# A change to a kernel

A Trainium2 kernel in raw Bass. Each change is traced through the code before it is run; then its result is given, and at the end why.

## The reference

~~~python
import numpy as np
import jax
import jax.numpy as jnp
def _softmax(x, axis=-1):
    return jax.nn.softmax(x, axis=axis)
def _gelu(x):
    return jax.nn.gelu(x, approximate=True)
def _silu(x):
    return jax.nn.silu(x)
def _sigmoid(x):
    return jax.nn.sigmoid(x)
def _layernorm(x, axis=-1, eps=1e-05):
    m = jnp.mean(x, axis=axis, keepdims=True)
    v = jnp.var(x, axis=axis, keepdims=True)
    return (x - m) / jnp.sqrt(v + eps)
def _scatter_add(tgt, idx, src, axis=0):
    return tgt.at[idx].add(src)
def _segment_sum(src, seg, n):
    return jax.ops.segment_sum(src, seg, n)
kernel_name = 'mk_adj_preln_d1_adj_r2_a017d9'
def setup_inputs(seed: int=0):
    np.random.seed(seed)
    _w = jnp.asarray
    def _rec_inputs():
        import jax
        import jax.numpy as jnp
        _gk = jax.random.key(seed)
        x = -0.0002928 + 1 * jax.random.normal(jax.random.fold_in(_gk, 1), (8192, 256), jnp.float32)
        _w = (1.0 + jnp.arange(8192, dtype=jnp.float32)) ** (-0.5)
        _w = _w / _w.mean()
        _pij = jnp.clip(0.000244141 * _w[:, None] * _w[None, :], 0.0, 1.0)
        _a = jax.random.uniform(jax.random.fold_in(_gk, 2), (8192, 8192)) < _pij
        _a = jnp.logical_or(_a, jnp.eye(8192, dtype=bool))
        _af = _a.astype(jnp.float32)
        _af = _af * jax.random.uniform(jax.random.fold_in(_gk, 3), (8192, 8192), jnp.float32, 0.05, 1)
        adj = _af
        return (x, adj)
    x, adj = _rec_inputs()
    def _L0_gnn_setup():
        import jax, jax.numpy as jnp
        import numpy as np
        EPS = 1e-08
        key = jax.random.key(seed)
        k1, k2, k3, k4 = jax.random.split(key, 4)
        N, IN, OUT = (4096, 256, 256)
        x = jax.random.normal(k1, (N, IN), dtype=jnp.float32)
        adj = jax.random.uniform(k2, (N, N), dtype=jnp.float32)
        W = jax.random.normal(k3, (OUT, IN), dtype=jnp.float32) * (1.0 / np.sqrt(IN))
        b = jax.random.normal(k4, (OUT,), dtype=jnp.float32) * 0.01
        return {'x': x, 'adj': adj, 'W': W, 'b': b}
    _L0_gnn_all = _L0_gnn_setup()
    _L0_gnn_in = {k: v for k, v in _L0_gnn_all.items() if k in ('W', 'b')}
    del _L0_gnn_all
    return {'x': x, 'adj': adj, 'L0_gnn_W': _L0_gnn_in['W'], 'L0_gnn_b': _L0_gnn_in['b']}
def reference(x, adj, L0_gnn_W, L0_gnn_b):
    import jax
    import jax.numpy as jnp
    def _L0_gnn_ref(x, adj, W, b):
        import jax, jax.numpy as jnp
        import numpy as np
        EPS = 1e-08
        deg = adj.sum(axis=1)
        dis = (deg + EPS) ** (-0.5)
        a_norm = dis[:, None] * adj * dis[None, :]
        h = a_norm @ x
        return h @ W.T + b
    h = jnp.maximum(_layernorm(x, axis=-1), 0.0)
    x = x + _L0_gnn_ref(h, adj, L0_gnn_W, L0_gnn_b)
    return x
_drawn_inputs = setup_inputs
def setup_inputs(seed=0):
    import zlib
    import numpy as np
    out = dict(_drawn_inputs(seed))
    spreads = {}
    factors = {'L0_gnn_b': 7.393}
    for name, (base, spread) in spreads.items():
        noise = np.random.default_rng([zlib.crc32(name.encode()), seed]).standard_normal(out[name].shape)
        drawn = base * np.exp(spread * noise) if base else spread * noise
        out[name] = jnp.asarray(drawn.astype(out[name].dtype))
    for name, factor in factors.items():
        out[name] = (out[name] * factor).astype(out[name].dtype)
    return out
~~~

## The kernel

This version passes the check below.

~~~python
from contextlib import ExitStack
import concourse.bass as bass
from concourse import mybir
F32 = mybir.dt.float32
F32R = mybir.dt.float32r
ALU = mybir.AluOpType
ACT = mybir.ActivationFunctionType
AX_X = mybir.AxisListType.X
LN_EPS = 1e-5
DEG_EPS = 1e-8
def gnn_block_kernel(nc, x, adj, W, b, out, part_dram):
    N, FD = x.shape
    T = 128
    B = 32
    Q = T // B
    S = 4
    V = 2
    UC = 1024
    RUN = UC // Q
    M = UC // T
    NC = N // UC
    HC = 2
    G = S * HC
    NQ = N // (S * T)
    QP = NQ // NC
    FH = FD // T
    ONES = 2
    E = 3
    L_UNITS = QP * NC * (NC - 1) // 2 + QP * E
    UNITS = QP * NC * NC
    L_TURNS = NQ
    E_TURN = QP * (E - 1)
    assert QP == 2 and FH == 2 and NC == 8 and M == HC * 4 and NC // 2 == E + 1
    FIRST_M = NC
    D_UNITS = NC + QP * NC * (NC - 1) // 2
    def counted(eng, name, start):
        reg = eng.alloc_register(name)
        eng.reg_mov(reg, start)
        return reg
    adj_rows = adj.rearrange("(r p) c -> p r c", p=T)
    adj_blocks = adj.rearrange("(r i) (c a l) -> a i r c l", i=B, a=Q, l=RUN)
    x_rows = x.rearrange("(r p) f -> p r f", p=T)
    x_cols = x.rearrange("(c a m j) f -> c a j m f", a=Q, m=M, j=B)
    out_rows = out.rearrange("(r p) f -> p r f", p=T)
    with ExitStack() as ctx:
        def sb(name, shape, dt=F32):
            return ctx.enter_context(nc.sbuf_tensor(name, shape, dt))
        def pb(name, shape):
            return ctx.enter_context(nc.psum_tensor(name, shape, F32))
        def sem(name):
            return ctx.enter_context(nc.semaphore(name))
        hs = sb("hs", [T, NC * M, 2 * FD + ONES], F32R)
        mt = sb("mt", [T, S, UC])
        dt_ = sb("dt_", [T, S, UC])
        tt = sb("tt", [T, 2, UC])
        hi = sb("hi", [T, 4, 4 * T], F32R)
        lo = sb("lo", [T, 4, 4 * T], F32R)
        dsum = sb("dsum", [T, QP, S * NC])
        deg = sb("deg", [T, QP, S])
        z = sb("z", [T, Q, QP * S])
        nx = sb("nx", [T, M, FD])
        part = sb("part", [T, S, FD + ONES])
        b_bc = sb("b_bc", [T, FD])
        w_sb = sb("w_sb", [T, FH, FD])
        wT = sb("wT", [T, FH, FD])
        totT = sb("totT", [T, FH, T])
        ident = sb("ident", [T, T])
        same = sb("same", [T, T])
        zeros = sb("zeros", [T, T], F32R)
        stats = sb("stats", [T, M, 6])
        mv = sb("mv", [T, M, 2])
        vare = sb("vare", [T, M])
        rstd = sb("rstd", [T, M])
        dege = sb("dege", [T, QP * S])
        disq = sb("disq", [T, QP * S])
        mhalf = sb("mhalf", [T, QP * S])
        disx = sb("disx", [T, M])
        dis = sb("dis", [T, NQ * S])
        tot = dt_[:, 0, :].rearrange("p (s f) -> p s f", s=S)
        xb = [dt_[:, v, :].rearrange("p (s f) -> p s f", s=S) for v in (1, 3)]
        res = dt_[:, 2, :].rearrange("p (s f) -> p s f", s=S)
        acc = [pb(f"acc{s}", [T, 512]) for s in range(S)]
        fin_t = pb("fin_t", [T, 512])
        fin_o = pb("fin_o", [T, 512])
        dis_ps = pb("dis_ps", [T, 512])
        m_loaded = [sem(f"m_loaded{v}") for v in range(S // V)]
        p0_loaded = [sem(f"p0_loaded{s}") for s in range(S)]
        d_loaded = [sem(f"d_loaded{s}") for s in range(S)]
        tt_ready = sem("tt_ready")
        hi_ready = sem("hi_ready")
        lo_ready = sem("lo_ready")
        pieces_used = sem("pieces_used")
        p0_summed = sem("p0_summed")
        d_summed = sem("d_summed")
        quad_summed = sem("quad_summed")
        deg_ready = sem("deg_ready")
        dsum_clear = sem("dsum_clear")
        z_ready = sem("z_ready")
        spread_ready = sem("spread_ready")
        dege_ready = sem("dege_ready")
        disq_ready = sem("disq_ready")
        disx_ready = sem("disx_ready")
        dis_ready = sem("dis_ready")
        nx_loaded = sem("nx_loaded")
        stats_done = sem("stats_done")
        mv_done = sem("mv_done")
        vare_ready = sem("vare_ready")
        rstd_ready = sem("rstd_ready")
        nx_scaled = sem("nx_scaled")
        nx_ready = sem("nx_ready")
        hs_hi = sem("hs_hi")
        hs_ready = sem("hs_ready")
        acc_read = sem("acc_read")
        part_stored = sem("part_stored")
        tot_loaded = sem("tot_loaded")
        tot_used = sem("tot_used")
        totT_ready = sem("totT_ready")
        fin_ready = sem("fin_ready")
        xb_loaded = sem("xb_loaded")
        xb_ready = sem("xb_ready")
        res_ready = sem("res_ready")
        o_ready = sem("o_ready")
        o_stored = sem("o_stored")
        w_loaded = sem("w_loaded")
        b_loaded = sem("b_loaded")
        wT_psum = sem("wT_psum")
        wT_ready = sem("wT_ready")
        ident_ready = sem("ident_ready")
        same_ready = sem("same_ready")
        fills_ready = sem("fills_ready")
        SAME_STEPS = 2 * Q
        FILLS = 5
        block = ctx.enter_context(nc.Block())
        @block.sync
        def _(sp):
            def load_p0(R, c, t, s):
                if t > 0:
                    sp.wait_ge(p0_summed, (t - 1) * S + s + 1)
                sp.dma_start(mt[:, s, :], adj_rows[:, R * S + s, c * UC:(c + 1) * UC]).then_inc(p0_loaded[s], 16)
            def load_m(R, c, u1, v):
                src = [adj_blocks[a, :, bass.ds((R * S + v * V) * Q, V * Q), bass.ds(c, 1), :] for a in range(Q)]
                for a in range(Q):
                    sp.compute_val(src[a].offset * 4)
                if u1 is None:
                    sp.wait_ge(p0_summed, (FIRST_M - 1) * S + (v + 1) * V)
                else:
                    turned = sp.compute_val(u1 * S + (v + 1) * V)
                    sp.wait_ge(tt_ready, turned)
                for a in range(Q):
                    sp.dma_start(mt[a * B:(a + 1) * B, v * V:(v + 1) * V, :].rearrange("i s (b l) -> i (s b) l", b=Q),
                                 src[a].rearrange("i r c l -> i (r c) l")).then_inc(m_loaded[v], 16)
            def load_d(R, c, d1, s):
                src = adj_rows[:, bass.ds(R * S + s, 1), bass.ds(c * UC, UC)]
                sp.compute_val(src.offset * 4)
                if d1 is not None:
                    sp.wait_ge(d_summed, d1 * S + (s + 1))
                sp.dma_start(dt_[:, s:s + 1, :], src).then_inc(d_loaded[s], 16)
            def both(R, i, u1, d1, Rm=None, c=None):
                for v in range(S // V):
                    load_m(R if Rm is None else Rm, i if c is None else c, u1, v)
                    for s in range(v * V, (v + 1) * V):
                        load_d(R, NC - 1 - i, d1, s)
            u_reg = counted(sp, "sp_u", 0)
            d_reg = counted(sp, "sp_d", NC - 1)
            def loop_both(R, first, end):
                with sp.Fori(first, end) as i:
                    both(R, i, sp.snap(u_reg), sp.snap(d_reg))
                    sp.reg_add(u_reg, u_reg, 1)
                    sp.reg_add(d_reg, d_reg, 1)
            def loop_only_d(R, first, end):
                with sp.Fori(first, end) as i:
                    for s in range(S):
                        load_d(R, NC - 1 - i, sp.snap(d_reg), s)
                    sp.reg_add(d_reg, d_reg, 1)
            def loop_only_m(R, first, end):
                with sp.Fori(first, end) as c:
                    for v in range(S // V):
                        load_m(R, c, sp.snap(u_reg), v)
                    sp.reg_add(u_reg, u_reg, 1)
            for R in range(QP):
                for i in range(NC // 2):
                    t = R * (NC // 2) + i
                    for s in range(S):
                        load_d(R, NC - 1 - i, t - 1 if t > 0 else None, s)
                        load_p0(R, i, t, s)
            both(QP, 0, None, NC - 1)
            sp.reg_add(d_reg, d_reg, 1)
            loop_only_d(QP, 1, NC - 1)
            loop_both(QP + 1, 0, 1)
            loop_only_d(QP + 1, 1, NC - 1)
            with sp.Fori(0, QP) as h:
                loop_both(QP * 2 + h, 0, 2)
                loop_only_d(QP * 2 + h, 2, NC - 2)
            with sp.Fori(0, QP) as h:
                loop_both(E * QP + h, 0, E)
                with sp.Fori(0, NC - 2 * E) as c:
                    both(E * QP + h, c + E, sp.snap(u_reg), sp.snap(d_reg), Rm=h, c=c)
                    sp.reg_add(u_reg, u_reg, 1)
                    sp.reg_add(d_reg, d_reg, 1)
                loop_only_m(h, NC - 2 * E, E)
            with sp.Fori(0, QP) as h:
                loop_both(NC // 2 * QP + h, 0, NC // 2)
            with sp.Fori(NC // 2 + 1, NC) as P:
                with sp.Fori(0, QP) as h:
                    loop_both(P * QP + h, 0, NC - P)
                    loop_only_m(P * QP + h, NC - P, P)
            for v in range(S // V):
                load_m(0, E, L_UNITS - 1, v)
            sp.reg_mov(u_reg, L_UNITS)
            loop_only_m(0, E + 1, NC)
            loop_only_m(1, E, NC)
            with sp.Fori(1, NC) as P:
                with sp.Fori(0, QP) as h:
                    loop_only_m(P * QP + h, P, NC)
        @block.tensor
        def _(pe):
            def products(u, c, k, sums):
                s, half = k // HC, k % HC
                end = 2 * FD + (ONES if sums else 0)
                pe.wait_ge(lo_ready, u * G + (k + 1))
                for j in range(4):
                    tile = bass.ds(c * M + (half * 4 + j), 1)
                    for piece, cols in ((hi, (0, FD)), (hi, (FD, end)), (lo, (FD, end))):
                        last = pe.matmul(acc[s][:, 0:cols[1] - cols[0]], piece[:, k % 4, j * T:(j + 1) * T],
                                         hs[:, tile, cols[0]:cols[1]], start=False, stop=True, skip_group_check=True)
                last.then_inc(pieces_used, 1)
            def clear(turn, s):
                if not (isinstance(turn, int) and turn == 0):
                    pe.wait_ge(acc_read, (turn - 1) * S + (s + 1))
                pe.matmul(acc[s][:, 0:2], zeros[:, :], zeros[:, 0:2], start=True, stop=True, skip_group_check=True)
            def spread(P):
                pe.wait_ge(z_ready, (P + 1) * Q)
                pe.matmul(dis_ps[:, 0:QP * S * Q], same[:, :], z[:, :, :], start=True, stop=True
                          ).then_inc(spread_ready, 1)
            def turn_total(n, s):
                pe.wait_ge(acc_read, (n + L_TURNS) * S + (s + 1))
                for f in range(FH):
                    last = pe.transpose(fin_t[:, f * T:(f + 1) * T], tot[:, s, f * T:(f + 1) * T], ident[:, :])
                last.then_inc(tot_used, 1)
            def times_w(n, s):
                pe.wait_ge(totT_ready, n * S + (s + 1))
                for f in range(FH):
                    last = pe.matmul(fin_o[:, 0:FD], totT[:, f, :], wT[:, f, :], start=(f == 0), stop=(f == FH - 1))
                last.then_inc(fin_ready, 1)
            def unit(u, c, turn=None, finish=None, spreads=None, new_h=False, sums=False):
                if new_h:
                    pe.wait_ge(hs_ready, (c + 1) * M)
                for k in range(G):
                    if turn is not None and k % HC == 0:
                        clear(turn, k // HC)
                    products(u, c, k, sums)
                    if spreads is not None and k == 2:
                        spread(spreads)
                    if finish is not None:
                        if 2 <= k <= 5:
                            times_w(finish, k - 2)
                        if 1 <= k <= 4:
                            turn_total(finish, k - 1)
            pe.wait_ge(ident_ready, 2)
            pe.wait_ge(same_ready, SAME_STEPS)
            pe.wait_ge(fills_ready, FILLS)
            pe.wait_ge(w_loaded, 16)
            for f in range(FH):
                for o in range(FH):
                    last = pe.transpose(fin_t[:, (f * FH + o) * T:(f * FH + o + 1) * T],
                                        w_sb[:, o, f * T:(f + 1) * T], ident[:, :])
            last.then_inc(wT_psum, 1)
            pe.wait_ge(wT_ready, 1)
            spread(0)
            for h in range(QP):
                unit(h, 0, turn=h, new_h=True, sums=True)
            u_reg = counted(pe, "pe_u", QP)
            def next_unit(c, **kw):
                unit(pe.snap(u_reg), c, **kw)
                pe.reg_add(u_reg, u_reg, 1)
            def loop_units(first, end, **kw):
                with pe.Fori(first, end) as c:
                    next_unit(c, **kw)
            for h in range(QP):
                next_unit(0, turn=QP + h, spreads=1 if h == 0 else None, sums=True)
                next_unit(1, new_h=True, sums=True)
            for h in range(QP):
                next_unit(0, turn=E_TURN + 2 * h, spreads=E - 1 if h == 0 else None, sums=True)
                loop_units(1, E, new_h=True, sums=True)
                next_unit(0, turn=E_TURN + 2 * h + 1, sums=True)
                loop_units(1, E, sums=True)
            with pe.Fori(E + 1, NC) as P:
                for h in range(QP):
                    next_unit(0, turn=P * QP + h, spreads=P - 1 if h == 0 else None, sums=True)
                    loop_units(1, P, new_h=True, sums=True)
            unit(L_UNITS, E, turn=L_TURNS, spreads=NC - 1)
            pe.reg_mov(u_reg, L_UNITS + 1)
            loop_units(E + 1, NC, new_h=True)
            next_unit(E, turn=L_TURNS + 1, finish=0)
            loop_units(E + 1, NC)
            with pe.Fori(1, NC - 1) as P:
                for h in range(QP):
                    next_unit(P, turn=P * QP + (h + L_TURNS), finish=P * QP + (h - 1))
                    loop_units(P + 1, NC)
            for h in range(QP):
                R = NQ - QP + h
                unit(UNITS - QP + h, NC - 1, turn=L_TURNS + R, finish=R - 1)
            for s in range(S):
                turn_total(NQ - 1, s)
                times_w(NQ - 1, s)
        @block.scalar
        def _(act):
            def upper(u, k):
                g = u * G + k
                s, half = k // HC, k % HC
                if half == 0:
                    act.wait_ge(tt_ready, u * S + (s + 1))
                if not (isinstance(u, int) and u == 0 and k < 4):
                    act.wait_ge(pieces_used, g - 3)
                nc.scalar.activation(hi[:, k % 4, :], tt[:, s % 2, half * 4 * T:(half + 1) * 4 * T], ACT.Copy
                                     ).then_inc(hi_ready, 1)
            def sum_d(h, i, d, s):
                act.wait_ge(d_loaded[s], (d + 1) * 16)
                at = bass.ds(s * NC + (NC - 1) - i, 1)
                nc.scalar.activation(dt_[:, s, :], dt_[:, s, :], ACT.Copy, accum_out=dsum[:, h, at]
                                     ).then_inc(d_summed, 1)
            def relu(P):
                act.wait_ge(nx_scaled, (P + 1) * M)
                nc.scalar.activation(nx[:, :, :], nx[:, :, :], ACT.Relu).then_inc(nx_ready, 1)
            def hs_upper(P, m):
                if m == 0:
                    act.wait_ge(disx_ready, (P + 1) * Q)
                    act.wait_ge(nx_ready, P + 1)
                nc.scalar.activation(hs[:, bass.ds(P * M + m, 1), FD:2 * FD], nx[:, m:m + 1, :], ACT.Copy,
                                     scale=disx[:, m:m + 1]).then_inc(hs_hi, 1)
            def copy_total(n, s):
                act.wait_ge(tot_used, n * S + (s + 1))
                nc.scalar.activation(totT[:, :, :], fin_t[:, 0:FD], ACT.Copy).then_inc(totT_ready, 1)
            def scale_rows(n, s):
                act.wait_ge(fin_ready, n * S + (s + 1))
                if s == 0 and not (isinstance(n, int) and n == 0):
                    act.wait_ge(o_ready, n)
                nc.scalar.activation(res[:, s, :], fin_o[:, 0:FD], ACT.Copy, scale=dis[:, bass.ds(n * S + s, 1)]
                                     ).then_inc(res_ready, 1)
            def spill(turn, u, s, taken):
                if s == 0 and not (isinstance(turn, int) and turn == 0):
                    act.wait_ge(part_stored, turn * 16)
                    act.wait_ge(deg_ready, taken)
                act.wait_ge(pieces_used, u * G + HC * (s + 1))
                nc.scalar.activation(part[:, s, :], acc[s][:, 0:FD + ONES], ACT.Copy).then_inc(acc_read, 1)
            READ_AT = [0, 0, 2, 4]
            HS_AFTER = {6: (0, 1, 2), 7: range(3, M)}
            def unit(u, h=None, i=None, d=None, spills=None, taken=None, finish=None, builds=None,
                     norms=None):
                for k in range(G):
                    if spills is not None:
                        for s in range(S):
                            if READ_AT[s] == k:
                                spill(spills, u - 1, s, spills if taken is None else taken)
                    upper(u, k)
                    if builds is not None:
                        for m in HS_AFTER.get(k, ()):
                            hs_upper(builds, m)
                    if finish is not None and 3 <= k <= 6:
                        if k > 3:
                            scale_rows(finish, k - 4)
                        copy_total(finish, k - 3)
                    if finish is not None and k == 7:
                        scale_rows(finish, S - 1)
                    if k % HC == HC - 1:
                        s = k // HC
                        if d is not None:
                            sum_d(h, i, d, s)
                if norms is not None:
                    relu(norms)
            u_reg = counted(act, "act_u", QP)
            d_reg = counted(act, "act_d", NC)
            def next_both(h, i, u=None, **kw):
                unit(act.snap(u_reg) if u is None else u, h=h, i=i, d=act.snap(d_reg), **kw)
                if u is None:
                    act.reg_add(u_reg, u_reg, 1)
                act.reg_add(d_reg, d_reg, 1)
            def loop_both(h, first, end):
                with act.Fori(first, end) as i:
                    next_both(h, i)
            def loop_only_d(h, first, end):
                with act.Fori(first, end) as i:
                    for s in range(S):
                        sum_d(h, i, act.snap(d_reg), s)
                    act.reg_add(d_reg, d_reg, 1)
            def loop_only_m(first, end):
                with act.Fori(first, end) as _:
                    unit(act.snap(u_reg))
                    act.reg_add(u_reg, u_reg, 1)
            def sums_free(R):
                act.wait_ge(dsum_clear, R - 1)
            def start_quad(P, h):
                after_e = isinstance(P, int) and P == E + 1 and h == 0
                next_both(h, 0, spills=P * QP + (h - 1), taken=P * QP + (h - 1 - QP) + (1 if after_e else 0),
                          builds=P - 1 if h == 0 else None, norms=P if h == 1 else None)
            act.wait_ge(fills_ready, FILLS)
            for h in range(QP):
                for i in range(NC // 2):
                    for s in range(S):
                        sum_d(h, i, h * (NC // 2) + i, s)
                if h == 0:
                    relu(0)
                    act.wait_ge(wT_psum, 1)
                    nc.scalar.activation(wT[:, :, :], fin_t[:, :], ACT.Copy).then_inc(wT_ready, 1)
            for m in range(M):
                hs_upper(0, m)
            for h in range(QP):
                sums_free(QP + h)
                next_both(h, 0, u=h, spills=0 if h else None, norms=1 if h == 1 else None)
                loop_only_d(h, 1, NC - 1)
            for h in range(QP):
                sums_free(2 * QP + h)
                next_both(h, 0, spills=QP + h - 1, builds=1 if h == 0 else None, norms=2 if h == 1 else None)
                next_both(h, 1)
                loop_only_d(h, 2, NC - 2)
            for h in range(QP):
                sums_free(E * QP + h)
                next_both(h, 0, spills=E_TURN + 2 * h - 1, builds=E - 1 if h == 0 else None,
                          norms=E if h == 1 else None)
                loop_both(h, 1, E)
                next_both(h, E, spills=E_TURN + 2 * h, taken=E_TURN + h)
                next_both(h, E + 1)
                loop_only_m(2, E)
            P = NC // 2
            for h in range(QP):
                sums_free(P * QP + h)
                start_quad(P, h)
                loop_both(h, 1, P)
            with act.Fori(NC // 2 + 1, NC - 1) as P:
                for h in range(QP):
                    sums_free(P * QP + h)
                    start_quad(P, h)
                    loop_both(h, 1, NC - P)
                    loop_only_m(NC - P, P)
            P = NC - 1
            for h in range(QP):
                sums_free(P * QP + h)
                start_quad(P, h)
                loop_only_m(1, P)
            unit(L_UNITS, spills=L_TURNS - 1, taken=L_TURNS - 1 - QP, builds=NC - 1)
            act.reg_mov(u_reg, L_UNITS + 1)
            def next_unit(**kw):
                unit(act.snap(u_reg), **kw)
                act.reg_add(u_reg, u_reg, 1)
            loop_only_m(E + 1, NC)
            next_unit(finish=0)
            loop_only_m(E + 1, NC)
            with act.Fori(1, NC - 1) as P:
                for h in range(QP):
                    next_unit(finish=P * QP + (h - 1))
                    loop_only_m(P + 1, NC)
            for h in range(QP):
                unit(UNITS - QP + h, finish=NQ - QP + h - 1)
            for s in range(S):
                copy_total(NQ - 1, s)
                scale_rows(NQ - 1, s)
        @block.vector
        def _(dve):
            def turn_slot(u, s):
                if s % V == 0:
                    dve.wait_ge(m_loaded[s // V], (u + 1) * (16 * Q))
                nc.vector.transpose(tt[:, s % 2, :].rearrange("p (m b i) -> p b m i", m=M, b=Q),
                                    mt[:, s, :].rearrange("p (b m j) -> p b m j", b=Q, m=M)).then_inc(tt_ready, 1)
            def lower(u, k):
                s, half = k // HC, k % HC
                dve.wait_ge(hi_ready, u * G + (k + 1))
                nc.vector.tensor_tensor(lo[:, k % 4, :], tt[:, s % 2, half * 4 * T:(half + 1) * 4 * T],
                                        hi[:, k % 4, :].bitcast(F32), ALU.subtract).then_inc(lo_ready, 1)
            def add_sums(turn, R, h):
                dve.wait_ge(acc_read, (turn + 1) * S)
                dve.wait_ge(quad_summed, R + 1)
                nc.vector.tensor_tensor(deg[:, h, :], deg[:, h, :], part[:, :, FD], ALU.add).then_inc(deg_ready, 1)
            def full(n, u, s):
                dve.wait_ge(tot_loaded, (n + 1) * 16)
                dve.wait_ge(pieces_used, u * G + HC * (s + 1))
                nc.vector.tensor_tensor(tot[:, s, :], tot[:, s, :], acc[s][:, 0:FD], ALU.add).then_inc(acc_read, 1)
            def quad_sums(P, h, d):
                if not (isinstance(P, int) and P == 0):
                    dve.wait_ge(dege_ready, P)
                dve.wait_ge(d_summed, d * S)
                nc.vector.tensor_reduce(deg[:, h, :], dsum[:, h, :].rearrange("p (s c) -> p s c", c=NC),
                                        AX_X, ALU.add).then_inc(quad_summed, 1)
                dve.wait_ge(quad_summed, P * QP + (h + 1))
                nc.vector.memset(dsum[:, h, :], 0.0).then_inc(dsum_clear, 1)
            def deg_eps(P):
                if isinstance(P, int) and P == 0:
                    dve.wait_ge(quad_summed, QP)
                else:
                    dve.wait_ge(deg_ready, P * QP)
                nc.vector.tensor_scalar(dege[:, :], deg[:, :, :].rearrange("p h s -> p (h s)"), DEG_EPS, None, ALU.add
                                        ).then_inc(dege_ready, 1)
            def fill_z(P):
                if not (isinstance(P, int) and P == 0):
                    dve.wait_ge(spread_ready, P)
                dve.wait_ge(disq_ready, P + 1)
                for b_ in range(Q):
                    p = slice(b_ * B, (b_ + 1) * B)
                    nc.vector.tensor_copy(z[p, b_, :], disq[p, :]).then_inc(z_ready, 1)
                nc.vector.tensor_copy(dis[:, bass.ds(P * (QP * S), QP * S)], disq[:, :]).then_inc(dis_ready, 1)
            def x_stats(P, ms):
                for m in ms:
                    if m == 0:
                        dve.wait_ge(nx_loaded, (P + 1) * (16 * Q))
                    nc.vector.bn_stats(stats[:, m, :], nx[:, m, :]).then_inc(stats_done, 1)
            def x_aggr(P):
                for m in range(M):
                    nc.vector.bn_aggr(mv[:, m, :], stats[:, m, :]).then_inc(mv_done, 1)
            def x_var(P):
                dve.wait_ge(mv_done, (P + 1) * M)
                nc.vector.tensor_scalar(vare[:, :], mv[:, :, 1], LN_EPS, None, ALU.add).then_inc(vare_ready, 1)
            def x_scale(P, ms):
                for m in ms:
                    if m == 0:
                        dve.wait_ge(rstd_ready, P + 1)
                    nc.vector.tensor_scalar(nx[:, m, :], nx[:, m, :], mv[:, m, 0:1], rstd[:, m:m + 1],
                                            ALU.subtract, ALU.mult).then_inc(nx_scaled, 1)
            def place_dis(P):
                dve.wait_ge(spread_ready, P + 1)
                for a in range(Q):
                    p = slice(a * B, (a + 1) * B)
                    nc.vector.tensor_copy(disx[p, :].rearrange("p (r b) -> p r b", b=Q),
                                          dis_ps[p, 0:Q * QP * S].rearrange("p (b r) -> p r b", b=Q)
                                          [:, a * HC:(a + 1) * HC, :]).then_inc(disx_ready, 1)
            def hs_lower(P, ms):
                for m in ms:
                    dve.wait_ge(hs_hi, P * M + (m + 1))
                    tile = bass.ds(P * M + m, 1)
                    nc.vector.scalar_tensor_tensor(out=hs[:, tile, 0:FD], in0=nx[:, m:m + 1, :],
                                                   scalar=disx[:, m:m + 1], in1=hs[:, tile, FD:2 * FD].bitcast(F32),
                                                   op0=ALU.mult, op1=ALU.subtract).then_inc(hs_ready, 1)
            READ_AT = [0, 1, 2, 4]
            HS_AFTER = {6: (0, 1, 2), 7: range(3, M)}
            def unit(u, h=None, spills=None, R=None, finish=None, builds=None, norms=None, ends=False):
                for k in range(G):
                    if k in READ_AT:
                        s = READ_AT.index(k)
                        if finish is not None:
                            full(finish, u - 1, s)
                    if norms is not None and k == 2:
                        dve.wait_ge(stats_done, (norms + 1) * M)
                    if spills is not None and k == 4:
                        add_sums(spills, R, h)
                    if builds is not None:
                        if k == 4:
                            deg_eps(builds)
                        if k == 5:
                            fill_z(builds)
                        if k == 6:
                            place_dis(builds)
                    lower(u, k)
                    if norms is not None and 5 <= k <= 6:
                        x_scale(norms, range((k - 5) * M // 2, (k - 4) * M // 2))
                    if k % HC == 0 and not (ends and k + HC == G):
                        if not (isinstance(u, int) and u == 0 and k == 0):
                            dve.wait_ge(lo_ready, u * G + k)
                        turn_slot(u, k // HC + 1) if k + HC < G else turn_slot(u + 1, 0)
                    if norms is not None:
                        if k < 2:
                            x_stats(norms, range(k * M // 2, (k + 1) * M // 2))
                        if k == 2:
                            x_aggr(norms)
                        if k == 3:
                            x_var(norms)
                    if builds is not None:
                        hs_lower(builds, HS_AFTER.get(k, ()))
            u_reg = counted(dve, "dve_u", QP)
            d_reg = counted(dve, "dve_d", NC + QP * sum(NC - P for P in range(1, NC // 2 + 1)))
            def next_unit(**kw):
                unit(dve.snap(u_reg), **kw)
                dve.reg_add(u_reg, u_reg, 1)
            def loop_units(first, end):
                with dve.Fori(first, end) as _:
                    next_unit()
            dve.wait_ge(fills_ready, FILLS)
            for h in range(QP):
                for i in range(NC // 2):
                    for s in range(S):
                        t = h * (NC // 2) + i
                        dve.wait_ge(p0_loaded[s], (t + 1) * 16)
                        nc.vector.tensor_reduce(dsum[:, h, s * NC + i:s * NC + i + 1], mt[:, s, :], AX_X, ALU.add
                                                ).then_inc(p0_summed, 1)
                if h == 0:
                    x_stats(0, range(M))
                    dve.wait_ge(stats_done, M)
                    x_aggr(0)
                    x_var(0)
                    x_scale(0, range(M))
                dve.wait_ge(p0_summed, (h + 1) * (NC // 2) * S)
                quad_sums(0, h, (h + 1) * (NC // 2))
            deg_eps(0)
            fill_z(0)
            place_dis(0)
            hs_lower(0, range(M))
            turn_slot(0, 0)
            for h in range(QP):
                unit(h, h=0, spills=0 if h else None, R=QP, norms=1 if h else None)
                quad_sums(1, h, NC + (NC - 1) * (h + 1))
            for h in range(QP):
                next_unit(h=1 - h, spills=QP + h - 1, R=2 * QP + h - 1, builds=1 if h == 0 else None,
                          norms=2 if h == 1 else None)
                next_unit()
                quad_sums(2, h, NC + QP * (NC - 1) + (h + 1) * (NC - 2))
            for h in range(QP):
                if h == 0:
                    next_unit(h=1, spills=E_TURN - 1, R=E * QP - 1, builds=E - 1)
                else:
                    next_unit(norms=E)
                loop_units(1, E)
                next_unit()
                loop_units(1, E)
                quad_sums(E, h, NC + QP * (NC - 1 + NC - 2) + (h + 1) * (NC - E))
                add_sums(E_TURN + 2 * h, E * QP + h, h)
            first = NC // 2
            for h in range(QP):
                next_unit(builds=E) if h == 0 else next_unit(h=0, spills=first * QP, R=first * QP, norms=first)
                loop_units(1, first)
                quad_sums(first, h, NC + QP * (NC - 1 + NC - 2 + NC - E) + (h + 1) * (NC - first))
            with dve.Fori(first + 1, NC) as P:
                for h in range(QP):
                    next_unit(h=1 - h, spills=P * QP + (h - 1), R=P * QP + (h - 1), builds=P - 1 if h == 0 else None,
                              norms=P if h == 1 else None)
                    loop_units(1, P)
                    with dve.Fori(P, NC) as i:
                        dve.reg_add(d_reg, d_reg, 1)
                    quad_sums(P, h, dve.snap(d_reg))
            unit(L_UNITS, h=1, spills=L_TURNS - 1, R=NQ - 1, builds=NC - 1)
            dve.reg_mov(u_reg, L_UNITS + 1)
            loop_units(E + 1, NC)
            dve.wait_ge(dis_ready, NC)
            next_unit(finish=0)
            loop_units(E + 1, NC)
            with dve.Fori(1, NC - 1) as P:
                for h in range(QP):
                    next_unit(finish=P * QP + (h - 1))
                    loop_units(P + 1, NC)
            for h in range(QP):
                unit(UNITS - QP + h, finish=NQ - QP + h - 1, ends=(h == QP - 1))
            for s in range(S):
                full(NQ - 1, UNITS - 1, s)
        @block.gpsimd
        def _(pool):
            def load_nx(P):
                if not (isinstance(P, int) and P == 0):
                    pool.wait_ge(hs_ready, P * M)
                for a in range(Q):
                    pool.dma_start(nx[a * B:(a + 1) * B, :, :],
                                   x_cols[bass.ds(P, 1), a].rearrange("c j m f -> (c j) m f")
                                   ).then_inc(nx_loaded, 16)
            def power_var(P):
                pool.wait_ge(vare_ready, P + 1)
                nc.gpsimd.tensor_tensor(rstd[:, :], vare[:, :], mhalf[:, 0:M], ALU.pow).then_inc(rstd_ready, 1)
            def power_deg(P):
                pool.wait_ge(dege_ready, P + 1)
                nc.gpsimd.tensor_tensor(disq[:, :], dege[:, :], mhalf[:, :], ALU.pow).then_inc(disq_ready, 1)
            def store_part(turn, R):
                pool.wait_ge(acc_read, turn * S + S)
                pool.dma_start(part_dram[:, bass.ds(R * S, S), :], part[:, :, 0:FD]).then_inc(part_stored, 16)
            def load_tot(n):
                if not (isinstance(n, int) and n == 0):
                    pool.wait_ge(tot_used, n * S)
                pool.dma_start(tot, part_dram[:, bass.ds(n * S, S), :]).then_inc(tot_loaded, 16)
            def load_xb(n, v):
                if not (isinstance(n, int) and n < 2):
                    pool.wait_ge(o_stored, (n - 1) * 16)
                pool.dma_start(xb[v], x_rows[:, bass.ds(n * S, S), :]).then_inc(xb_loaded, 16)
            def add_bias(n, v):
                pool.wait_ge(xb_loaded, (n + 1) * 16)
                bias = b_bc[:, :].rearrange("p (s f) -> p s f", s=1).to_broadcast([T, S, FD])
                nc.gpsimd.tensor_tensor(xb[v], xb[v], bias, ALU.add).then_inc(xb_ready, 1)
            def output(n, v):
                pool.wait_ge(xb_ready, n + 1)
                pool.wait_ge(res_ready, n * S + S)
                nc.gpsimd.tensor_tensor(xb[v], xb[v], res, ALU.add).then_inc(o_ready, 1)
                pool.wait_ge(o_ready, n + 1)
                if isinstance(n, int):
                    rows = n * S
                else:
                    pool.reg_add(out_reg, out_reg, S)
                    rows = pool.snap(out_reg, min_val=S, max_val=(NQ - 2) * S)
                pool.dma_start(out_rows[:, bass.ds(rows, S), :], xb[v]).then_inc(o_stored, 16)
            load_nx(0)
            pool.dma_start(w_sb[:, :, :], W.rearrange("(q p) f -> p q f", p=T)).then_inc(w_loaded, 16)
            pool.dma_start(b_bc[:, :], b.partition_broadcast(T)).then_inc(b_loaded, 16)
            nc.gpsimd.memset(z[:, :, :], 0.0).then_inc(fills_ready, 1)
            nc.gpsimd.memset(hs[:, :, 2 * FD:2 * FD + ONES].bitcast(F32), 1.0).then_inc(fills_ready, 1)
            nc.gpsimd.memset(dsum[:, :, :], 0.0).then_inc(fills_ready, 1)
            nc.gpsimd.memset(mhalf[:, :], -0.5).then_inc(fills_ready, 1)
            nc.gpsimd.memset(zeros[:, :].bitcast(F32), 0.0).then_inc(fills_ready, 1)
            nc.gpsimd.memset(ident[:, :], 0.0).then_inc(ident_ready, 1)
            nc.gpsimd.memset(same[:, :], 0.0).then_inc(same_ready, 1)
            pool.wait_ge(ident_ready, 1)
            nc.gpsimd.affine_select(out=ident[:, :], in_=ident[:, :], compare_op=ALU.not_equal, fill=1.0, base=0,
                                    pattern=[[-1, T]], channel_multiplier=1).then_inc(ident_ready, 1)
            for n, off in enumerate(range(-(Q - 1), Q)):
                pool.wait_ge(same_ready, n + 1)
                nc.gpsimd.affine_select(out=same[:, :], in_=same[:, :], compare_op=ALU.not_equal, fill=1.0,
                                        base=off * B, pattern=[[-1, T]], channel_multiplier=1
                                        ).then_inc(same_ready, 1)
            pool.wait_ge(fills_ready, FILLS)
            power_var(0)
            power_deg(0)
            load_nx(1)
            power_var(1)
            store_part(0, QP)
            power_deg(1)
            store_part(1, QP + 1)
            load_nx(2)
            power_var(2)
            store_part(2, QP + 2)
            power_deg(E - 1)
            store_part(E_TURN - 1, E * QP - 1)
            load_nx(E)
            store_part(E_TURN, E * QP)
            power_var(E)
            store_part(E_TURN + 1, 0)
            store_part(E_TURN + 2, E * QP + 1)
            power_deg(E)
            store_part(E_TURN + 3, 1)
            load_nx(E + 1)
            power_var(E + 1)
            store_part(E_TURN + 4, (E + 1) * QP)
            with pool.Fori(E + 2, NC) as P:
                power_deg(P - 1)
                store_part(P * QP - 1, P * QP - 1)
                load_nx(P)
                power_var(P)
                store_part(P * QP, P * QP)
            power_deg(NC - 1)
            store_part(NQ - 1, NQ - 1)
            pool.wait_ge(part_stored, 16 * L_TURNS)
            pool.wait_ge(b_loaded, 16)
            pool.wait_ge(d_summed, D_UNITS * S)
            load_tot(0)
            load_xb(0, 0)
            add_bias(0, 0)
            load_tot(1)
            load_xb(1, 1)
            output(0, 0)
            add_bias(1, 1)
            out_reg = counted(pool, "pool_out", 0)
            with pool.Fori(1, NQ // 2) as w:
                for v in range(2):
                    load_tot(w * 2 + v)
                    load_xb(w * 2 + v, v)
                    output(w * 2 + (v - 1), 1 - v)
                    add_bias(w * 2 + v, v)
            output(NQ - 1, 1)
            pool.wait_ge(o_stored, 16 * NQ)
_INS = ["x", "adj", "L0_gnn_W", "L0_gnn_b"]
def kernel(**inputs):
    import numpy as _np
    import concourse.bacc as _bacc
    from concourse import mybir as _mybir
    from concourse.bass_utils import run_bass_kernel_spmd as _run
    nc = _bacc.Bacc("TRN2", target_bir_lowering=False, num_devices=1)
    arrays, args = {}, []
    for name in _INS:
        a = _np.ascontiguousarray(inputs[name])
        arrays[f"in_{name}_dram"] = a
        args.append(nc.dram_tensor(f"in_{name}_dram", a.shape, _mybir.dt.from_np(a.dtype), kind="ExternalInput").ap())
    shape = inputs["x"].shape
    out = nc.dram_tensor("out_0_dram", shape, _mybir.dt.float32, kind="ExternalOutput").ap()
    part = nc.dram_tensor("part_dram", (128, shape[0] // 128, shape[1]), _mybir.dt.float32, kind="Internal").ap()
    gnn_block_kernel(nc, *args, out, part)
    r = _run(nc, [arrays], core_ids=[0])
    return r.results[0]["out_0_dram"]
~~~

## The check

Each version is built for the chip and then run in the instruction-level simulator with its race detector on. The run must end, and the outputs must be finite and agree with the reference within bounds. A version can fail by a data race, a semaphore race, a deadlock, NaN or inf, wrong values, a read of memory that it has not written, or a refusal by the build. The simulator fills memory that was never written with NaN and refuses most reads of bytes that still belong to an earlier tile.

## Change 1, to the kernel above

~~~diff
--- before.py
+++ after.py
@@ -71,6 +71,7 @@
         mv = sb("mv", [T, M, 2])
         vare = sb("vare", [T, M])
         rstd = sb("rstd", [T, M])
+        shift = sb("shift", [T, M])
         dege = sb("dege", [T, QP * S])
         disq = sb("disq", [T, QP * S])
         mhalf = sb("mhalf", [T, QP * S])
@@ -106,7 +107,7 @@
         mv_done = sem("mv_done")
         vare_ready = sem("vare_ready")
         rstd_ready = sem("rstd_ready")
-        nx_scaled = sem("nx_scaled")
+        shift_ready = sem("shift_ready")
         nx_ready = sem("nx_ready")
         hs_hi = sem("hs_hi")
         hs_ready = sem("hs_ready")
@@ -319,9 +320,12 @@
                 at = bass.ds(s * NC + (NC - 1) - i, 1)
                 nc.scalar.activation(dt_[:, s, :], dt_[:, s, :], ACT.Copy, accum_out=dsum[:, h, at]
                                      ).then_inc(d_summed, 1)
-            def relu(P):
-                act.wait_ge(nx_scaled, (P + 1) * M)
-                nc.scalar.activation(nx[:, :, :], nx[:, :, :], ACT.Relu).then_inc(nx_ready, 1)
+            def normalise(P):
+                act.wait_ge(shift_ready, P + 1)
+                for m in range(M):
+                    last = nc.scalar.activation(nx[:, m, :], nx[:, m, :], ACT.Relu, bias=shift[:, m:m + 1],
+                                                scale=rstd[:, m:m + 1])
+                last.then_inc(nx_ready, 1)
             def hs_upper(P, m):
                 if m == 0:
                     act.wait_ge(disx_ready, (P + 1) * Q)
@@ -367,7 +371,7 @@
                         if d is not None:
                             sum_d(h, i, d, s)
                 if norms is not None:
-                    relu(norms)
+                    normalise(norms)
             u_reg = counted(act, "act_u", QP)
             d_reg = counted(act, "act_d", NC)
             def next_both(h, i, u=None, **kw):
@@ -399,7 +403,7 @@
                     for s in range(S):
                         sum_d(h, i, h * (NC // 2) + i, s)
                 if h == 0:
-                    relu(0)
+                    normalise(0)
                     act.wait_ge(wT_psum, 1)
                     nc.scalar.activation(wT[:, :, :], fin_t[:, :], ACT.Copy).then_inc(wT_ready, 1)
             for m in range(M):
@@ -508,12 +512,10 @@
             def x_var(P):
                 dve.wait_ge(mv_done, (P + 1) * M)
                 nc.vector.tensor_scalar(vare[:, :], mv[:, :, 1], LN_EPS, None, ALU.add).then_inc(vare_ready, 1)
-            def x_scale(P, ms):
-                for m in ms:
-                    if m == 0:
-                        dve.wait_ge(rstd_ready, P + 1)
-                    nc.vector.tensor_scalar(nx[:, m, :], nx[:, m, :], mv[:, m, 0:1], rstd[:, m:m + 1],
-                                            ALU.subtract, ALU.mult).then_inc(nx_scaled, 1)
+            def x_shift(P):
+                dve.wait_ge(rstd_ready, P + 1)
+                nc.vector.scalar_tensor_tensor(out=shift[:, :], in0=mv[:, :, 0], scalar=-1.0, in1=rstd[:, :],
+                                               op0=ALU.mult, op1=ALU.mult).then_inc(shift_ready, 1)
             def place_dis(P):
                 dve.wait_ge(spread_ready, P + 1)
                 for a in range(Q):
@@ -536,7 +538,7 @@
                         s = READ_AT.index(k)
                         if finish is not None:
                             full(finish, u - 1, s)
-                    if norms is not None and k == 2:
+                    if norms is not None and k == 3:
                         dve.wait_ge(stats_done, (norms + 1) * M)
                     if spills is not None and k == 4:
                         add_sums(spills, R, h)
@@ -548,18 +550,18 @@
                         if k == 6:
                             place_dis(builds)
                     lower(u, k)
-                    if norms is not None and 5 <= k <= 6:
-                        x_scale(norms, range((k - 5) * M // 2, (k - 4) * M // 2))
+                    if norms is not None and k == 6:
+                        x_shift(norms)
                     if k % HC == 0 and not (ends and k + HC == G):
                         if not (isinstance(u, int) and u == 0 and k == 0):
                             dve.wait_ge(lo_ready, u * G + k)
                         turn_slot(u, k // HC + 1) if k + HC < G else turn_slot(u + 1, 0)
                     if norms is not None:
-                        if k < 2:
-                            x_stats(norms, range(k * M // 2, (k + 1) * M // 2))
-                        if k == 2:
+                        if k < 3:
+                            x_stats(norms, range(k * 3, min((k + 1) * 3, M)))
+                        if k == 3:
                             x_aggr(norms)
-                        if k == 3:
+                        if k == 4:
                             x_var(norms)
                     if builds is not None:
                         hs_lower(builds, HS_AFTER.get(k, ()))
@@ -584,7 +586,7 @@
                     dve.wait_ge(stats_done, M)
                     x_aggr(0)
                     x_var(0)
-                    x_scale(0, range(M))
+                    x_shift(0)
                 dve.wait_ge(p0_summed, (h + 1) * (NC // 2) * S)
                 quad_sums(0, h, (h + 1) * (NC // 2))
             deg_eps(0)
~~~

### Trace

1. The diff, in order.
   - `shift` is a new [128, 8] fp32 SBUF buffer, 32 bytes per partition.
   - Semaphore `nx_scaled` is replaced by `shift_ready`.
   - ScalarE: `relu(P)`, one Relu over all of `nx`, becomes `normalise(P)`, eight Relu activations with `bias=shift[:, m:m + 1]` and `scale=rstd[:, m:m + 1]`. Only the last increments `nx_ready`. Both call sites are renamed.
   - VectorE: `x_scale`, which wrote `nx` in place, becomes `x_shift`, which writes `shift` from `mv` and `rstd`.
   - VectorE `unit`: the `stats_done` wait moves from k=2 to k=3, `x_stats` to k=0..2, `x_aggr` to k=3, `x_var` to k=4, and the last step to k=6. The prologue call is swapped.

2. Space, in bytes per partition.
   - `hs` is 64*514*4 = 131584; `mt` and `dt_` add 32768; `tt`, `hi`, `lo` add 24576, giving 188928.
   - `dsum` 256, `deg` 32, `z` 128, `nx` 8192, `part` 4128 give 201664.
   - `b_bc` 1024, `w_sb` 2048, `wT` 2048, `totT` 1024, and three 512 tiles give 209344.
   - `stats` 192, `mv` 64, six 32-byte vectors (`vare`, `rstd`, `dege`, `disq`, `mhalf`, `disx`) and `dis` 256 give 210048. With `shift` the total is 210080, against about 208 KiB. It fits by about 2,700 bytes, and the semaphore count is unchanged.

3. Operands. The Trainium skill's ScalarE page gives `func(scale * in + bias)` with scale and bias as immediates or [128,1] pointers, so both pointer operands are legal. `x_shift` is a VectorE op with fp32 SBUF inputs that both start at partition 0: `mv[:, :, 0]` (8 elements, step 2) and `rstd` (8). Its scalar is the immediate -1.0. Shapes agree. The value is relu(x*rstd - mean*rstd), which equals relu((x-mean)*rstd) up to fp32 rounding.

4. Do the regrouped loops cover all of M? With M=8, `range(k * 3, min((k + 1) * 3, M))` gives 0..2, 3..5, 6..7, eight increments of `stats_done`. The k=3 wait for (norms+1)*8 stands before `lower(u, 3)`, hence before `x_aggr` in that trip. `x_var` at k=4 waits `mv_done` at (P+1)*8, all issued at k=3. For norms=1 the values are 16 and 16; for norms=7 they are 64 and 64.

5. Who writes `shift`, `rstd` and `mv` before first use? `x_shift(0)` waits `rstd_ready` >= 1, posted by GpSimd's `power_var(0)`; `mv` is complete because `x_var` waited `mv_done`. ScalarE's `normalise(0)` waits `shift_ready` >= 1, and that increment follows both. The chain also carries `nx`: the loads reach VectorE through `nx_loaded`, the `bn_stats` reads are finished by `stats_done`, and then come `mv_done`, `vare_ready`, `rstd_ready`, `shift_ready`. ScalarE's in-place write therefore races neither the load nor the statistics.

6. Is an increment on only the eighth activation enough for the first seven? Consumers are `hs_upper` behind `nx_ready` and VectorE's `hs_lower` behind `hs_hi`. The skill's PSUM page states that ScalarE's queue is strict FIFO, and engine-attached increments fire on completion. The passing kernel also leans on this order: `scale_rows(n, s-1)` reads `fin_o`, and PE's next `times_w` overwrites it after waiting only on `totT_ready`, posted by the later `copy_total(n, s)`. Each activation touches a separate `nx[:, m, :]`, so the eight do not depend on one another.

7. ScalarE is now a new reader of `rstd`. Can `power_var(P)` overwrite it while `normalise(P-1)` still reads? On GpSimd, `load_nx(P)` precedes `power_var(P)` and waits `hs_ready` >= P*8. Those increments come from `hs_lower(P-1)`, which waits `hs_hi`, posted by `hs_upper(P-1, m)`, which follows `nx_ready` >= P, posted by the last activation of `normalise(P-1)`. For P=1 that is 8, then 1. For P=7 it is 56, then 7. Closed in the printed lines.

8. The same question for `shift` and `mv`. `x_shift(P)` needs `rstd_ready` P+1, hence `power_var(P)`, hence the chain of step 7, so ScalarE's reads of the old `shift` are done. `x_aggr(P)` overwrites `mv`, whose last reader `x_shift(P-1)` has completed: VectorE's own wait on `hs_hi` in `hs_lower(P-1)` comes behind `shift_ready` P. This carries what the removed `nx_scaled` carried.

9. Can the later `x_var` deadlock? At k=4 `add_sums` now precedes it, so power_var(P) waits behind a spill.
   - Turn 0 (norms=1): `add_sums(0)` needs `acc_read` 4 and `quad_summed` 3. `spill(0)` has no GpSimd wait, and the third quad sum was issued earlier.
   - norms=2: `spill(2)` needs `part_stored` 32, that is `store_part(0)` and `store_part(1)`, both ahead of `power_var(2)`.
   - norms=3: VectorE's unit has no spill; ScalarE's `spill(5)` needs turns 0..4, and turn 4 is stored before `power_var(3)`.
   - norms=4: `spill(8)` needs turns 0..7, the last being `store_part(E_TURN + 3, 1)`, before `power_var(4)`.
   - norms=5..7: `spill(2P)` needs turn 2P-1, stored before `load_nx(P)`.
   In each case `add_sums` can finish without `power_var(P)`.

10. The wait at k=6: `x_shift` needs only GpSimd's `power_var`, whose sole wait is `vare_ready`, posted at k=4. ScalarE reaches `normalise` after `upper(u, 7)`; that upper's `pieces_used` wait g-3 needs PE through k=3's products block only up to index 4, and `lower` up to k=4 has already been issued. No cycle appears. The `norms` lists agree on both engines: 0, 1, 2, 3, 4 and 5..7, giving one `shift_ready` each, always posted by VectorE alone, so the threshold P+1 is met by just one increment.

11. Weighing. The riskiest new access is ScalarE's read of `rstd` against the next `power_var`; it is closed by `pool.wait_ge(hs_ready, P * M)` in `load_nx`. The single `nx_ready` increment is closed by ScalarE's FIFO order. No fault was found, so the forecast is a pass.

Verdict before the run: it passes the check (chance of passing: 91 in 100).

### Result

The version passed the check.

## Why change 1 passed

A near version deadlocked:

~~~text
DeadlockException: Deadlock detected!
simulate(): machine quiescent with 41 timeline(s) still parked — deadlock:
  core 0 I-10421: parked on SemWait { wait: SyncWait { sync_type: semaphore, id: 100, ant_name: Some("m_loaded0"), wait_mode: sem_ge_imm, wait_value: Some(192), wait_reg: None }, receive_overhead_ns: 7 }
  core 0 I-12738: parked on SemWait { wait: SyncWait { sync_type: semaphore, id: 121, ant_name: Some("dege_ready"), wait_mode: sem_ge_imm, wait_value: Some(2), wait_reg: None }, receive_overhead_ns: 35 }
[cut]
~~~

From that version to this one:

~~~diff
--- before.py
+++ after.py
@@ -539,7 +539,5 @@
                         if finish is not None:
                             full(finish, u - 1, s)
-                    if norms is not None and k == 7:
-                        x_shift(norms)
-                    if norms is not None and k == 4:
+                    if norms is not None and k == 3:
                         dve.wait_ge(stats_done, (norms + 1) * M)
                     if spills is not None and k == 4:
@@ -553,4 +551,6 @@
                             place_dis(builds)
                     lower(u, k)
+                    if norms is not None and k == 6:
+                        x_shift(norms)
                     if k % HC == 0 and not (ends and k + HC == G):
                         if not (isinstance(u, int) and u == 0 and k == 0):
@@ -558,9 +558,9 @@
                         turn_slot(u, k // HC + 1) if k + HC < G else turn_slot(u + 1, 0)
                     if norms is not None:
-                        if k < 4:
-                            x_stats(norms, range(k * M // 4, (k + 1) * M // 4))
+                        if k < 3:
+                            x_stats(norms, range(k * 3, min((k + 1) * 3, M)))
+                        if k == 3:
+                            x_aggr(norms)
                         if k == 4:
-                            x_aggr(norms)
-                        if k == 5:
                             x_var(norms)
                     if builds is not None:
~~~

The fragile point is where `x_shift(norms)` stands on VectorE. At k=6, `turn_slot(u + 1, 0)` waits for the next unit's load, and for norms=1 that load depends on this norm.

For norms=1 (u=1), ScalarE ends the unit in `normalise(1)`, waiting for `shift_ready` 2. Its next work is `loop_only_d`, whose `sum_d` calls free the `dt_` slots. SP must issue those quad loads, each behind `d_summed`, before it reaches unit 2's `load_m`. Unit 2's load therefore needs `x_shift(1)`.

This version issues `x_shift(norms)` directly after `lower(u, k)` at k=6, ahead of `turn_slot`. The starting kernel had `x_scale` in the same place, at k=5 and k=6.

The near version ran it at k=7, behind the wait. Its message fits: `m_loaded0` at 192 is (2+1)*64, which only `turn_slot(2, 0)` asks for. The park on `dege_ready` 2 is likely GpSimd in `power_deg(1)`, past `power_var(1)`: `rstd` was then available and only `x_shift` was stuck. The pair is not named by the message; the cycle is read from the code.

The deciding rule comes from the code: an in-order queue must post what a later wait on it depends on before it reaches that wait.

On a chip. No chip run of this version is shown, and a pass in the simulator leaves that open.

The trace in hindsight. The space total (210080 of about 212,800 bytes) and the spill cases of step 9 recount correctly.

Step 10 should have decided it, but followed only what `x_shift` and `upper(u, 7)` need. It never asked what `turn_slot(u + 1, 0)`, next on VectorE at k=6, waits for, so the one placement that the near run shows to be fatal was left unexamined. Step 11 named the `rstd` overwrite as the riskiest access; steps 7 and 8 do close it.

The pass is consistent with steps 6 to 9: in the simulator the single `nx_ready` increment and the later `x_var` raised no race and no hang.

To carry over. When a producing step is moved within an in-order engine's unit, list the waits it now stands before or behind, and follow each through the loading queue and the consumer to see whether it needs that very step.
